# A change to a kernel

A Trainium2 kernel in Tile for eight cores. Each change is traced through the code before it is run; then its result is given, and at the end why.

## The inputs

From the reference program:

~~~python
kernel_name = 'mk_cond_seq_d2_seqx_r8_4e81e3'
~~~

The reference program's inputs, by name, type and shape, before any split over the cores:

~~~text
x: bfloat16 [2, 512, 144]
cond_1152: bfloat16 [2, 144]
L0_cond_w_adaln: bfloat16 [144, 864]
L0_cond_b_adaln: bfloat16 [864]
L0_cond_w_qkv: bfloat16 [144, 432]
L0_cond_b_qkv: bfloat16 [432]
L0_cond_w_proj: bfloat16 [144, 144]
L0_cond_b_proj: bfloat16 [144]
L0_cond_w_gate: bfloat16 [144, 4]
L0_cond_w1: bfloat16 [4, 144, 576]
L0_cond_b1: bfloat16 [4, 576]
L0_cond_w2: bfloat16 [4, 576, 144]
L0_cond_b2: bfloat16 [4, 144]
L1_cond_w_qkv: bfloat16 [144, 432]
L1_cond_b_qkv: bfloat16 [432]
L1_cond_w_proj: bfloat16 [144, 144]
L1_cond_b_proj: bfloat16 [144]
L1_cond_w_fc1: bfloat16 [144, 576]
L1_cond_b_fc1: bfloat16 [576]
L1_cond_w_fc2: bfloat16 [576, 144]
L1_cond_b_fc2: bfloat16 [144]
L1_cond_w_ada: bfloat16 [144, 864]
L1_cond_b_ada: bfloat16 [864]
~~~

## The kernel

This version passes the check below.

~~~python
import concourse.bass as bass
from concourse import mybir
from concourse.libnrt import (
    PhysicalAddress,
    get_dma_mask_from_physical,
    logical_to_physical_core_id,
)
from concourse.masks import make_identity
BF16 = mybir.dt.bfloat16
F16 = mybir.dt.float16
F32 = mybir.dt.float32
ALU = mybir.AluOpType
ACTF = mybir.ActivationFunctionType
AX = mybir.AxisListType
ENG = mybir.EngineType
C = 144
NTOK = 128
CA, CB = 128, 16
HC = C // 2
ROWS = (HC, HC + 1)
H, HD = 16, 9
PVH = 5
PA, PB = 14 * HD, 2 * HD
VW = H * (HD + 1)
E, HID = 4, 576
SCALE = float(HD) ** -0.5
EPS = 1e-6
EXP_SET = "natural_log_exp_and_others"
GELU_SET = "gelu_apprx_tanh_and_others"
def input_shard_spec():
    return {"x": ("core_a", None, None), "cond_1152": ("core_a", None)}
def _engines(src, dst, want, taken):
    free = get_dma_mask_from_physical(src, dst) & ~taken
    mine = [e for e in range(16) if free >> e & 1][:want]
    assert len(mine) == want
    return sum(1 << e for e in mine)
class _InOrder:
    def __init__(self, tc, eng):
        self._tc, self._eng = tc, eng
    def __getattr__(self, name):
        fn = getattr(self._eng, name)
        def call(*a, **k):
            ins = fn(*a, **k)
            self._tc.keep_in_program_order(ins)
            return ins
        return call
def kernel(tc, ins, outs):
    nc = tc.nc
    with (
        tc.tile_pool(name="sb", bufs=1) as sb,
        tc.tile_pool(name="wk", bufs=2) as wk,
        tc.tile_pool(name="pp", bufs=1, space=bass.MemoryType.PSUM) as pp,
    ):
        _Kernel(tc, nc, ins, outs[0], sb, wk, pp).run()
class _Kernel:
    def __init__(self, tc, nc, ins, out, sb, wk, pp):
        self.tc, self.nc, self.ins, self.out = tc, nc, ins, out
        self.sb, self.wk, self.pp = sb, wk, pp
        self.turn = {}
        self.V = _InOrder(tc, nc.vector)
        self.S = _InOrder(tc, nc.scalar)
        self.G = _InOrder(tc, nc.gpsimd)
        self.P = _InOrder(tc, nc.tensor)
    def T(self, name, shape, dt):
        return self.sb.tile(shape, dt, name=name, tag=name)
    BANKS = {"S": (0, 3), "M": (3, 1), "T": (4, 4)}
    def PS(self, tag, shape, dt, name):
        n = 1
        for d in shape[1:]:
            n *= d
        size = 2 if n * (2 if dt == F16 else 4) > 2048 else 1
        lo, num = self.BANKS[tag]
        at = -(-self.turn.get(tag, 0) // size) * size % num
        self.turn[tag] = at + size
        return self.pp.tile(shape, dt, tag=f"{tag}{at}_{size}_{name}", bufs=1, name=name, offset=(lo + at) * 2048)
    def mm2(self, dst, lhs, rhs):
        for c in range(2):
            self.P.matmul(dst, lhsT=lhs(c), rhs=rhs(c), start=c == 0, stop=c == 1)
    def mm2_first(self, tiles):
        for t in tiles:
            dst, lhs, rhs = t[0]
            self.P.matmul(dst, lhsT=lhs(0), rhs=rhs(0), start=True, stop=False)
        for t in tiles:
            dst, lhs, rhs = t[0]
            self.P.matmul(dst, lhsT=lhs(1), rhs=rhs(1), start=False, stop=True)
            for dst, lhs, rhs in t[1:]:
                self.mm2(dst, lhs, rhs)
    def warm(self, n):
        t = self.PS("S", [128, 512], F32, "warm")
        for _ in range(n):
            self.P.matmul(t[:], lhsT=self.zer[:, 0:128], rhs=self.zer[:], start=True, stop=True)
    def load_w(self, eng, t, w, b, cut=CA):
        eng.dma_start(out=t[0:cut, 0], in_=w[0:cut, :])
        eng.dma_start(out=t[0:C - cut, 1], in_=w[cut:C, :])
        if b is not None:
            eng.dma_start(out=t[C - cut:C - cut + 1, 1], in_=b[:].rearrange("(o n) -> o n", o=1))
    def load_ada(self, l, w, b):
        t = self.wada[l]
        self.nc.sync.dma_start(out=t[0:HC], in_=w[:, :].rearrange("(k p) n -> p k n", k=2))
        self.nc.sync.dma_start(out=t[HC:HC + 1, 1], in_=b[:].rearrange("(o n) -> o n", o=1))
    def transpose_z(self, z, zp, j):
        for c in range(2):
            self.P.transpose(out=zp[c][:, j * 128:(j + 1) * 128], in_=z[:, c * 128:(c + 1) * 128],
                             identity=self.ident[:])
    def modulation(self):
        mp = self.PS("T", [128, 4], F32, "modp")
        for i in range(4):
            lo = i // 2 * C + i % 2 * CA
            self.mm2(mp[:, i:i + 1], lambda c: self.wada[0][0:ROWS[c], c, lo:lo + 128],
                     lambda c: self.sc[0:ROWS[c], c:c + 1])
        for p in range(2):
            self.V.tensor_scalar(out=self.modT[:, 2 * p:2 * p + 2], in0=mp[:, 2 * p:2 * p + 2],
                                 scalar1=float(p), scalar2=None, op0=ALU.add)
    def scale_rows(self):
        sp = self.PS("S", [128, 3, C], F32, "scalep")
        for n, (l, p) in enumerate(((0, 4), (1, 1), (1, 4))):
            self.mm2(sp[:, n, :], lambda c: self.scb[0:ROWS[c], c, :],
                     lambda c: self.wada[l][0:ROWS[c], c, p * C:(p + 1) * C])
        return lambda: self.S.activation(self.srow[:], sp[:], ACTF.Identity, bias=self.one[:])
    def gate_rows(self, l, tag):
        self.gp = gp = self.PS(tag, [128, 2, C], F32, f"gatep{l}")
        for n, p in enumerate((2, 5)):
            self.mm2(gp[:, n, :], lambda c: self.scb[0:ROWS[c], c, :],
                     lambda c, p=p: self.wada[l][0:ROWS[c], c, p * C:(p + 1) * C])
    def gate_out(self, l):
        self.S.activation(self.gate[l][:], self.gp[:], ACTF.Copy)
    def fold_gate(self, pairs, gate):
        for d, s, (lo, hi) in pairs:
            shape = list(d.shape)
            gb = gate[lo:hi, :]
            for _ in range(len(shape) - 2):
                gb = gb.unsqueeze(1)
            self.G.tensor_tensor(out=d, in0=s, in1=gb.to_broadcast(shape), op=ALU.mult)
    def modulate(self, dst, zp):
        m = self.modT
        self.V.tensor_scalar(out=dst[0], in0=zp[0], scalar1=m[:, 2:3],
                             scalar2=m[:, 0:1], op0=ALU.mult, op1=ALU.add)
        self.S.activation(dst[1], zp[1], ACTF.Identity,
                          scale=m[0:CB, 3:4], bias=m[0:CB, 1:2])
    def rstd(self, rs, var):
        self.S.activation(rs, var, ACTF.Ln, bias=self.eps[:])
        self.S.activation(rs, rs, ACTF.Exp, scale=-0.5)
    def ln_apply(self, dst, src, mean, rs):
        self.V.tensor_scalar(out=dst, in0=src, scalar1=mean, scalar2=rs, op0=ALU.subtract, op1=ALU.mult)
    def ln_one(self, xt, l, shift, row, nm, dst, then_gelu):
        V = self.V
        st = self.wk.tile([128, 6], F32, name=f"st{nm}", tag="st1")
        mv = self.wk.tile([128, 2], F32, name=f"mv{nm}", tag="mv1")
        rs = self.wk.tile([128, 1], F32, name=f"rs{nm}", tag="rs1")
        V.bn_stats(st[:], xt)
        V.bn_aggr(mv[:], st[:])
        self.rstd(rs[:], mv[:, 1:2])
        if then_gelu:
            self.S.preload_act_table_set(GELU_SET)
        z = self.zpad[0]
        V.scalar_tensor_tensor(out=z[:, 0:C], in0=xt, scalar=mv[:, 0:1], in1=self.srow[:, row, :],
                               op0=ALU.subtract, op1=ALU.mult)
        dg = self.wk.tile([128, 128], F16, name=f"dg{nm}", tag="dg1")
        V.tensor_scalar(out=dg[:], in0=self.ident[:], scalar1=rs[:], scalar2=None, op0=ALU.mult)
        zp = [self.PS("S", [128, 128], F32, f"zp{nm}{c}") for c in range(2)]
        for c in range(2):
            lo = shift * C + c * CA
            for k in range(2):
                self.P.matmul(zp[c][:], lhsT=self.wada[l][0:ROWS[k], k, lo:lo + 128],
                              rhs=self.scb[0:ROWS[k], k, :], start=k == 0, stop=False)
        for c in range(2):
            self.P.matmul(zp[c][:], lhsT=z[:, c * 128:(c + 1) * 128], rhs=dg[:], start=False, stop=True)
        if then_gelu:
            self.warm(1)
        V.tensor_copy(out=dst[0], in_=zp[0][:])
        if then_gelu:
            V.tensor_copy(out=dst[1], in_=zp[1][0:CB, :])
        else:
            self.S.activation(dst[1], zp[1][0:CB, :], ACTF.Copy)
    def attention(self, l, rhs_q, rhs_k, lhs_v, late=lambda: None):
        P, V, S, G, PS = self.P, self.V, self.S, self.G, self.PS
        q4, qT, kT, vt, mpad, qA = self.q4, self.qT, self.kT, self.vt, self.mpad, self.qA
        tps, pts = {}, {}
        def wcols(w, c, g):
            return w[:, c, 4 * g:4 * g + 4, :].rearrange("p h d -> p (h d)")
        def mm_keys(dst, g, lo, hi):
            self.mm2(dst, lambda c: wcols(self.wkp, c, g), lambda c: rhs_k(c, lo, hi))
        def first_keys(lo, hi, on_act):
            kp = PS("S", [128, hi - lo], F32, f"kp{l}_0_{lo}")
            mm_keys(kp[:], 0, lo, hi)
            if on_act:
                S.activation(kT[:, 0, lo:hi], kp[:], ACTF.Copy)
            else:
                V.tensor_copy(out=kT[:, 0, lo:hi], in_=kp[:])
        def queries0():
            qp0 = PS("T", [128, 128], F32, f"qpa{l}")
            self.mm2(qp0[:], lambda c: wcols(self.wqp, c, 0), rhs_q)
            for i in (0, 2):
                V.tensor_tensor(out=q4[:, 0, i:i + 2], in0=qp0[:].unsqueeze(1).to_broadcast([128, 2, 128]),
                                in1=self.bmask[:, i:i + 2].unsqueeze(2).to_broadcast([128, 2, 128]), op=ALU.mult)
        def queries(tag):
            qp = PS(tag, [128, 3, 128], F32, f"qpb{l}")
            for g in range(1, 4):
                self.mm2(qp[:, g - 1, :], lambda c: wcols(self.wqp, c, g), rhs_q)
            S.activation(qT[:, 1:4, :], qp[:], ACTF.Copy)
            for i in range(4):
                r = slice(32 * i, 32 * i + 32)
                G.tensor_copy(out=q4[r, 1:4, i, :], in_=qT[r, 1:4, :])
        vp = None
        def values(js):
            for j in js:
                self.mm2(vp[:, j // 2, (j % 2) * VW:(j % 2 + 1) * VW], lambda c: lhs_v(c, j),
                         lambda c: self.wvp[:, c].rearrange("p h d -> p (h d)"))
        def values_out():
            S.activation(vt[:, :, 0:H, :].rearrange("p (a j) h d -> p a j (h d)", a=2),
                         vp[:, :, 0:2 * VW].rearrange("p a (j x) -> p a j x", j=2), ACTF.Copy)
        if l == 0:
            first_keys(0, 256, True)
            self.gate_rows(0, "T")
            queries0()
            first_keys(256, 512, True)
            queries("S")
            self.gate_out(0)
            vp = PS("T", [128, 2, 512], F32, f"vp{l}")
            values((0, 1))
            self.after_strips()
        else:
            queries0()
            queries("T")
            self.gate_rows(1, "M")
            self.gate_out(1)
            vp = PS("T", [128, 2, 512], F32, f"vp{l}")
            values((0,))
            first_keys(0, 128, True)
            k23 = PS("T", [128, 2, 512], F32, f"kp{l}_23")
            for g in (2, 3):
                mm_keys(k23[:, g - 2, 0:128], g, 0, 128)
            yield
            first_keys(128, 384, True)
            first_keys(384, 512, False)
            k1 = PS("S", [128, 512], F32, f"kp{l}_1")
            mm_keys(k1[:], 1, 0, 512)
            S.activation(kT[:, 1, :], k1[:], ACTF.Copy)
        om = None
        def score(u, k):
            g, i = u // 2, 2 * (u % 2) + k
            sp = PS("S", [128, 512], F32, f"s{l}_{u}_{k}")
            P.matmul(sp[:], lhsT=q4[:, g, i, :], rhs=kT[:, g, :], start=True, stop=True)
            V.tensor_reduce(out=mpad[:, u, 32 * i:32 * i + 1], in_=sp[:], axis=AX.X, op=ALU.max)
        def sub_max(u, qp=None):
            g, lo = u // 2, 64 * (u % 2)
            if qp is None:
                qp = om[:, 256:384] if u < 6 else PS("S", [128, 128], F32, f"qp{l}_{u}")
            if g == 0:
                for i in (lo // 32, lo // 32 + 1):
                    P.matmul(qp[:], lhsT=self.ident[:], rhs=q4[:, 0, i, :], start=i == lo // 32, stop=False)
            else:
                P.matmul(qp[:], lhsT=self.ident[:], rhs=qT[:, g, :], start=True, stop=False)
            P.matmul(qp[:], lhsT=mpad[:, u, :], rhs=self.ident[:], start=False, stop=True)
            if u < 7:
                S.activation(qA[lo:lo + 64, g, :], qp[lo:lo + 64, :], ACTF.Copy)
            else:
                V.tensor_copy(out=qA[lo:lo + 64, g, :], in_=qp[lo:lo + 64, :])
        def logits(u):
            g = u // 2
            tp = PS("T", [128, 2, 4, 128], F32, f"t{l}_{u}")
            for c in range(4):
                for k in range(2):
                    i = 2 * (u % 2) + k
                    r = slice(32 * i, 32 * i + 32)
                    P.matmul(tp[:, k, c, :], lhsT=kT[r, g, c * 128:(c + 1) * 128], rhs=qA[r, g, :],
                             start=True, stop=True)
            tps[u] = tp
        def exp(u, ks=(0, 1)):
            if u not in pts:
                pts[u] = self.wk.tile([128, 2, 4, 128], F16, name=f"p{l}_{u}", tag="pt", bufs=8)
            a, b = ks[0], ks[-1] + 1
            S.activation(pts[u][:, a:b], tps[u][:, a:b], ACTF.Exp, scale=SCALE)
        def pv(u):
            for k in range(2):
                h = 2 * u + k
                dst = opsum[:, h:h + PVH, :] if u < 7 else last[:, k:k + PVH, :]
                for c in range(4):
                    P.matmul(dst, lhsT=pts[u][:, k, c, :], rhs=vt[:, c, h:h + PVH, :], start=c == 0, stop=c == 3)
        score(0, 0)
        score(0, 1)
        if l == 0:
            k1 = PS("M", [128, 512], F32, f"kp{l}_1")
            mm_keys(k1[:], 1, 0, 512)
            S.activation(kT[:, 1, :], k1[:], ACTF.Copy)
            score(1, 0)
            values((2, 3))
            values_out()
            score(1, 1)
        else:
            values((1, 2, 3))
            values_out()
            score(1, 0)
            score(1, 1)
        if l == 0:
            k2 = PS("T", [128, 512], F32, f"kp{l}_2")
            mm_keys(k2[:], 2, 0, 512)
            qps = PS("T", [128, 2, 128], F32, "qp01")
            sub_max(0, qps[:, 0, :])
            S.activation(kT[:, 2, :], k2[:], ACTF.Copy)
            score(2, 0)
            score(2, 1)
            sub_max(1, qps[:, 1, :])
        else:
            om = PS("M", [128, 512], F32, f"om{l}")
            mm_keys(k23[:, 0, 128:], 2, 128, 512)
            sub_max(0)
            mm_keys(k23[:, 1, 128:], 3, 128, 512)
            S.activation(kT[:, 2:4, :], k23[:], ACTF.Copy)
            score(2, 0)
            score(2, 1)
        logits(0)
        for u in range(1, 8):
            if u == 1 and l == 0:
                exp(0)
                score(3, 0)
                k3 = PS("M", [128, 512], F32, f"kp{l}_3")
                mm_keys(k3[:], 3, 0, 512)
                S.activation(kT[:, 3, :], k3[:], ACTF.Copy)
                om = PS("M", [128, 512], F32, f"om{l}")
                score(3, 1)
                logits(1)
                continue
            sub_max(u)
            if u == 2:
                opsum = om[:, 0:(H + PVH - 1) * (HD + 1)].rearrange("p (h d) -> p h d", d=HD + 1)
            exp(u - 1)
            if u < 6:
                score(u + 2, 0)
                score(u + 2, 1)
            elif u == 6:
                pv(0)
            else:
                pv(1)
                pv(2)
            logits(u)
        exp(7, (0,))
        exp(7, (1,))
        for u in range(3, 7):
            pv(u)
        self.normalize(l, opsum, 0, 14)
        self.late_out = late()
        last = PS("S", [128, PVH + 1, HD + 1], F32, f"ol{l}")
        pv(7)
        self.normalize(l, last, 14, 16)
        self.warm(1)
        yield
    def normalize(self, l, src, lo, hi):
        n = hi - lo
        rcp = self.T(f"rcp{l}_{lo}", [128, n], F32)
        self.V.reciprocal(rcp[:], src[:, 0:n, HD])
        self.V.tensor_tensor(out=self.zpad[1][:, lo * HD:hi * HD].rearrange("p (h d) -> p h d", h=n),
                             in0=src[:, 0:n, 0:HD], in1=rcp[:].unsqueeze(2).to_broadcast([128, n, HD]),
                             op=ALU.mult)
    def attn_out(self, l, wp, after_proj, res_pe):
        V, S, P, PS = self.V, self.S, self.P, self.PS
        o = self.zpad[1]
        oa = PS("T", [128, 128], F16, f"oTa{l}")
        ob = PS("T", [128, 128], F16, f"oTb{l}")
        yp = PS("T", [128, C], F32, f"y{l}")
        P.transpose(out=oa[0:PA, :], in_=o[:, 0:PA], identity=self.ident[:])
        S.activation(self.oT[0:PA, 0, :], oa[0:PA, :], ACTF.Copy)
        for n, r in enumerate(res_pe):
            P.matmul(yp[:], lhsT=self.ident[:], rhs=r, start=n == 0, stop=False)
        P.transpose(out=ob[0:PB, :], in_=o[:, PA:C], identity=self.ident[:])
        V.tensor_copy(out=self.oT[0:PB, 1, :], in_=ob[0:PB, :])
        P.matmul(yp[:], lhsT=self.oT[0:PA, 0, :], rhs=wp[0:PA, 0, :], start=False, stop=False)
        P.matmul(yp[:], lhsT=self.oT[:, 1, :], rhs=wp[:, 1, :], start=False, stop=True)
        after_proj()
        return yp
    def run(self):
        tc, nc, ins, T, PS = self.tc, self.nc, self.ins, self.T, self.PS
        V, S, G, P = self.V, self.S, self.G, self.P
        sy = nc.sync
        S.preload_act_table_set(EXP_SET)
        pe_own = nc.tensor.partition_id() % 4
        xb = T("xb", [128, 4, C], BF16)
        sy.dma_start(out=xb[:], in_=ins["x"][0, :, :].rearrange("(p j) c -> p j c", j=4))
        self.eps = T("eps", [128, 1], F32)
        self.zer = T("zer", [128, 512], BF16)
        cond = T("cond", [HC, 2], BF16)
        V.memset(self.eps[:], EPS)
        cv = ins["cond_1152"][0, :]
        for k, eng in ((0, S), (1, G)):
            eng.dma_start(out=cond[:, k:k + 1], in_=cv[k * HC:(k + 1) * HC].rearrange("(p o) -> p o", o=1))
        self.wada = [T(f"wada{l}", [HC + 1, 2, 6 * C], BF16) for l in range(2)]
        V.memset(self.zer[:], 0.0)
        self.warm(5)
        self.load_ada(0, ins["L0_cond_w_adaln"], ins["L0_cond_b_adaln"])
        wqkv = [T(f"wqkv{l}", [128, 2, 3 * C], BF16) for l in range(2)]
        S.dma_start(out=wqkv[0][:, 0], in_=ins["L0_cond_w_qkv"][0:CA, :])
        G.dma_start(out=wqkv[0][0:CB, 1], in_=ins["L0_cond_w_qkv"][CA:C, :])
        G.dma_start(out=wqkv[0][CB:CB + 1, 1], in_=ins["L0_cond_b_qkv"][:].rearrange("(o n) -> o n", o=1))
        self.sc = sc = T("c_silu", [HC + 1, 2], F16)
        wqp = T("wqp", [128, 2, H, 32], F16)
        wkp = T("wkp", [128, 2, H, 32], F16)
        wvp = T("wvp", [128, 2, H, HD + 1], F16)
        hT0 = T("hT0", [128, 2, 512], F16)
        V.memset(wqp[:], 0.0)
        V.memset(wkp[:], 0.0)
        V.memset(wvp[:], 0.0)
        V.memset(hT0[:, 1, :], 0.0)
        V.memset(sc[:], 1.0)
        self.ident = T("ident", [128, 128], F16)
        G.memset(self.ident[:], 0.0)
        tc.keep_in_program_order(nc.gpsimd.affine_select(
            out=self.ident[:], in_=self.ident[:], pattern=[[-1, 128]], base=0, channel_multiplier=1,
            compare_op=ALU.not_equal, fill=1.0))
        G.memset(hT0[0:32, 1, :], 1.0)
        self.bmask = T("bmask", [128, 4], F16)
        G.memset(self.bmask[:], 0.0)
        for i in range(4):
            G.memset(self.bmask[32 * i:32 * i + 32, i:i + 1], 1.0)
        self.zpad = [T(f"zpad{i}", [128, 256], F16) for i in range(4)]
        for z in self.zpad:
            V.memset(z[:, C:256], 0.0)
        self.modT = T("modT", [128, 4], F32)
        self.srow = T("srow", [128, 3, C], F32)
        self.one = T("one", [128, 1], F32)
        G.memset(self.one[:], 1.0)
        self.gate = [T(f"gate{l}", [128, 2, C], F32) for l in range(2)]
        self.scb = T("c_bcast", [HC + 1, 2, 128], F16)
        def prep(l, dst, base, at):
            w = wqkv[l][:, :, base * C:(base + 1) * C].rearrange("p k (h d) -> p k h d", d=HD)
            G.tensor_copy(out=dst[:, 0, :, at:at + HD], in_=w[:, 0])
            G.tensor_copy(out=dst[0:CB + 1, 1, :, at:at + HD], in_=w[0:CB + 1, 1])
        one = T("brow", [32, 1], F32)
        G.memset(one[:], 1.0)
        tc.keep_in_program_order(nc.gpsimd.affine_select(
            out=one[:], in_=one[:], pattern=[[0, 1]], base=-CB, channel_multiplier=1,
            compare_op=ALU.is_equal, fill=0.0))
        G.tensor_scalar(out=wkp[0:32, 1, :, 0:1].rearrange("p h o -> p (h o)"),
                        in0=one[:].to_broadcast([32, H]), scalar1=-1.0, scalar2=None, op0=ALU.mult)
        G.tensor_copy(out=wvp[0:32, 1, :, HD:HD + 1].rearrange("p h o -> p (h o)"),
                      in_=one[:].to_broadcast([32, H]))
        st = T("st0", [128, 4, 6], F32)
        mv = T("mv0", [128, 4, 2], F32)
        rs = T("rs0", [128, 4], F32)
        ex = T("c_ex", [HC, 2], F32)
        S.activation(ex[:], cond[:], ACTF.Exp, scale=-1.0)
        V.bn_stats(st[:, 0, :], xb[:, 0, :])
        V.bn_stats(st[:, 1, :], xb[:, 1, :])
        V.bn_aggr(mv[:, 0, :], st[:, 0, :])
        V.tensor_scalar(out=ex[:], in0=ex[:], scalar1=1.0, scalar2=None, op0=ALU.add)
        V.bn_aggr(mv[:, 1, :], st[:, 1, :])
        self.rstd(rs[:, 0:2], mv[:, 0:2, 1])
        V.bn_stats(st[:, 2, :], xb[:, 2, :])
        V.reciprocal(ex[:], ex[:])
        V.bn_stats(st[:, 3, :], xb[:, 3, :])
        V.tensor_tensor(out=sc[0:HC, :], in0=cond[:], in1=ex[:], op=ALU.mult)
        V.bn_aggr(mv[:, 2, :], st[:, 2, :])
        V.bn_aggr(mv[:, 3, :], st[:, 3, :])
        self.rstd(rs[:, 2:4], mv[:, 2:4, 1])
        for j in range(2):
            self.ln_apply(self.zpad[j][:, 0:C], xb[:, j, :], mv[:, j, 0:1], rs[:, j:j + 1])
        self.modulation()
        for j in range(2, 4):
            self.ln_apply(self.zpad[j][:, 0:C], xb[:, j, :], mv[:, j, 0:1], rs[:, j:j + 1])
        prep(0, wqp, 0, 1)
        prep(0, wkp, 1, 1)
        G.tensor_copy(out=self.scb[:], in_=sc[:].unsqueeze(2).to_broadcast([HC + 1, 2, 128]))
        prep(0, wvp, 2, 0)
        self.mpad = T("mpad", [128, 8, 128], F16)
        G.memset(self.mpad[:].bitcast(F32), 0.0)
        self.q4 = T("q4", [128, 4, 4, 128], F16)
        G.memset(self.q4[:, 1:4].bitcast(F32), 0.0)
        zp = [[PS("S" if c else "T", [128, 256], F16, f"zp0_{i}{c}") for c in range(2)] for i in range(2)]
        for i in range(2):
            for j in range(2):
                self.transpose_z(self.zpad[2 * i + j], zp[i], j)
            cs = slice(i * 256, (i + 1) * 256)
            self.modulate((hT0[:, 0, cs], hT0[0:CB, 1, cs]), (zp[i][0][:], zp[i][1][0:CB, :]))
        self.turn["T"] += 1
        xown = T("xown", [128, C], BF16)
        pid = nc.sync.partition_id()
        sy.dma_start(out=xown[:],
                     in_=ins["x"][0, bass.ds((pid % 4) * 128, 128), :].rearrange("(p j) c -> j p c", j=4))
        wproj = [T(f"wproj{l}", [128, 2, C], BF16) for l in range(2)]
        self.load_w(sy, wproj[0], ins["L0_cond_w_proj"], ins["L0_cond_b_proj"], PA)
        wgate = T("wgate", [128, 2, E], BF16)
        w1 = T("w1", [128, 2, E, HID], BF16)
        w1d = ins["L0_cond_w1"]
        sy.dma_start(out=w1[:, 0], in_=w1d[:, 0:CA, :].rearrange("e c h -> c e h"))
        w2 = T("w2", [128, E, 5, C], BF16)
        w2d = ins["L0_cond_w2"]
        for e in range(E):
            sy.dma_start(out=w2[:, e, 0:4, :], in_=w2d[e, 0:512, :].rearrange("(k p) c -> p k c", p=128))
        sy.dma_start(out=w2[64:128, :, 4, :], in_=w2d[:, 512:576, :].rearrange("e p c -> p e c"))
        sy.dma_start(out=w2[0:1, :, 4, :], in_=ins["L0_cond_b2"][:, :].rearrange("(o e) c -> o e c", o=1))
        self.load_w(sy, wqkv[1], ins["L1_cond_w_qkv"], ins["L1_cond_b_qkv"])
        self.load_w(sy, wproj[1], ins["L1_cond_w_proj"], ins["L1_cond_b_proj"], PA)
        wf1 = T("wf1", [128, 2, HID], BF16)
        wf2 = T("wf2", [128, 5, C], BF16)
        wf2d = ins["L1_cond_w_fc2"]
        sy.dma_start(out=wf2[:, 0:4, :], in_=wf2d[0:512, :].rearrange("(k p) c -> p k c", p=128))
        sy.dma_start(out=wf2[64:128, 4, :], in_=wf2d[512:576, :])
        sy.dma_start(out=wf2[0:1, 4, :], in_=ins["L1_cond_b_fc2"][:].rearrange("(o c) -> o c", o=1))
        def late_loads():
            G.memset(wgate[:], 0.0)
            G.memset(w1[:, 1].bitcast(F32), 0.0)
            G.memset(wf1[:, 1].bitcast(F32), 0.0)
            self.load_w(sy, wgate, ins["L0_cond_w_gate"], None)
            sy.dma_start(out=w1[0:CB, 1], in_=w1d[:, CA:C, :].rearrange("e c h -> c e h"))
            sy.dma_start(out=w1[CB:CB + 1, 1], in_=ins["L0_cond_b1"][:, :].rearrange("(o e) h -> o e h", o=1))
            self.load_ada(1, ins["L1_cond_w_ada"], ins["L1_cond_b_ada"])
            self.load_w(sy, wf1, ins["L1_cond_w_fc1"], ins["L1_cond_b_fc1"])
        self.qT = T("qT", [128, 4, 128], F16)
        self.kT = T("kT", [128, 4, 512], F16)
        self.vt = T("vt", [128, 4, H + PVH - 1, HD + 1], F16)
        G.memset(self.vt[:, :, H:, :], 0.0)
        self.qA = T("qA", [128, 4, 128], F16)
        self.oT = T("oT", [128, 2, 128], F16)
        self.wqp, self.wkp, self.wvp = wqp, wkp, wvp
        own = hT0[:].rearrange("p c (j t) -> p c j t", j=4)
        at0 = self.attention(0, lambda c: own[:, c, :, bass.ds(pe_own * 32, 32)],
                             lambda c, lo, hi: hT0[:, c, lo:hi],
                             lambda c, j: hT0[:, c, j * 128:(j + 1) * 128],
                             late=self.scale_rows)
        self.after_strips = late_loads
        next(at0)
        G.memset(self.oT[:, 1, :], 0.0)
        G.memset(self.oT[0:32, 1, :], 1.0)
        wpf = [T(f"wpf{l}", [128, 2, C], F16) for l in range(2)]
        for l in range(2):
            G.memset(wpf[l][:, 1, :], 0.0)
        w2f = T("w2f", [128, E, 5, C], F16)
        G.memset(w2f[0:64, :, 4, :], 0.0)
        wf2f = T("wf2f", [128, 5, C], F16)
        G.memset(wf2f[0:64, 4, :], 0.0)
        hm = T("hm", [128, E, 5, 128], F16)
        hf_ = T("hf", [128, 5, 128], F16)
        G.memset(hm[0:64, :, 4, :], 0.0)
        G.memset(hm[0:1, :, 4, :], 1.0)
        G.memset(hf_[0:64, 4, :], 0.0)
        G.memset(hf_[0:1, 4, :], 1.0)
        hTm = T("hTm", [128, 2, 128], F16)
        G.memset(hTm[:, 1, :], 0.0)
        G.memset(hTm[0:32, 1, :], 1.0)
        hT1 = T("hT1", [128, 4, 2, 128], F16)
        G.memset(hT1[:, :, 1, :], 0.0)
        G.memset(hT1[0:32, :, 1, :], 1.0)
        oall = T("oall", [128, 2, 4, C], BF16)
        G.memset(oall[:], 0.0)
        def proj_pairs(l):
            return ((wpf[l][0:PA, 0, :], wproj[l][0:PA, 0, :], (0, PA)),
                    (wpf[l][0:PB + 1, 1, :], wproj[l][0:PB + 1, 1, :], (0, PB + 1)))
        self.fold_gate(proj_pairs(0), self.gate[0][:, 0, :])
        self.fold_gate([(w2f[:, e, 0:4, :], w2[:, e, 0:4, :], (0, 128)) for e in range(E)]
                       + [(w2f[lo:hi, :, 4, :], w2[lo:hi, :, 4, :], (lo, hi)) for lo, hi in ((64, 128), (0, 1))], self.gate[0][:, 1, :])
        prep(1, wqp, 0, 1)
        prep(1, wkp, 1, 1)
        prep(1, wvp, 2, 0)
        with tc.collective(replica_groups=[list(range(8))], shared_outs=[hT1[:], oall[:]], sems=3) as cc:
            self.rest(cc, xown, wpf, w1, w2f, wgate, wf1, wf2f, hm, hf_, hTm, hT1, oall, proj_pairs, wf2)
    def rest(self, cc, xown, wpf, w1, w2f, wgate, wf1, wf2f, hm, hf_, hTm, hT1, oall,
             proj_pairs, wf2):
        tc, nc, T, PS = self.tc, self.nc, self.T, self.PS
        V, S, G, P = self.V, self.S, self.G, self.P
        sem_h, sem_near, sem_far = cc.sems
        x1 = T("x1", [128, C], F32)
        def after_proj():
            self.late_out()
            self.warm(4)
        yp = self.attn_out(0, wpf[0], after_proj, (xown[:],))
        self.ln_one(yp[:], 0, 3, 0, "m", (hTm[:, 0, :], hTm[0:CB, 1, :]), True)
        def block(dst, w, lo):
            return dst, (lambda c: w[:, c, lo:lo + 128]), (lambda c: hTm[:, c, :])
        def hidden_tile(w, nm, k0=0, k1=4, tag="S"):
            p = PS(tag, [128, k1 - k0, 128], F32, f"h{nm}{k0}")
            return p, [block(p[:, k - k0, :], w, k * 128) for k in range(k0, k1)]
        def hidden(dst, w, nm, k0=0, k1=4, tag="S"):
            p, blocks = hidden_tile(w, nm, k0, k1, tag)
            for b in blocks:
                self.mm2(*b)
            gelu(dst[:, k0:k1, :], p[:])
        def gelu(dst, src):
            S.activation(dst, src, ACTF.Gelu_apprx_tanh)
        S.activation(x1[:], yp[:], ACTF.Copy)
        lg = T("lg", [128, 8], F32)
        V.memset(lg[:], -3.0e38)
        lp = PS("T", [128, E], F32, "lp")
        rp = PS("T", [128, E, 128], F32, "hrem")
        pa, ba = hidden_tile(w1[:, :, 0, :], "m0", 0, 2)
        pb, bb = hidden_tile(w1[:, :, 0, :], "m0", 2, 4)
        self.mm2_first([[(lp[:], lambda c: hTm[:, c, :], lambda c: wgate[:, c, :])], ba, bb,
                        [block(rp[:, e, :], w1[:, :, e, :], HID - 128) for e in range(E)]])
        gelu(hm[:, 0, 0:2, :], pa[:])
        gelu(hm[:, 0, 2:4, :], pb[:])
        V.tensor_copy(out=lg[:, 0:E], in_=lp[:])
        top = T("top", [128, 8], F32)
        V.max(out=top[:], in_=lg[:])
        nmid = T("nmid", [128, 1], F32)
        V.tensor_scalar(out=nmid[:], in0=top[:, 0:1], scalar1=top[:, 1:2], scalar2=-0.5, op0=ALU.add, op1=ALU.mult)
        msk = T("msk", [128, E], F32)
        V.tensor_scalar(out=msk[:], in0=lg[:, 0:E], scalar1=top[:, 1:2], scalar2=0.5, op0=ALU.is_ge, op1=ALU.mult)
        th = T("th", [128, E], F32)
        S.activation(th[:], lg[:, 0:E], ACTF.Tanh, bias=nmid[:])
        gelu(hm[64:128, :, 4, :], rp[64:128])
        hidden(hm[:, 1, 0:4, :], w1[:, :, 1, :], "m1")
        hidden(hm[:, 2, 0:4, :], w1[:, :, 2, :], "m2", tag="M")
        cw = T("cw", [128, E], F32)
        V.scalar_tensor_tensor(out=cw[:], in0=th[:], scalar=1.0, in1=msk[:], op0=ALU.add, op1=ALU.mult)
        x2 = T("x2", [128, C], F32)
        acc = [x1]
        def expert(e):
            ep = PS("T", [128, C], F32, f"ep{e}")
            for n, k in enumerate((4, 0, 1, 2, 3)):
                P.matmul(ep[:], lhsT=hm[:, e, k, :], rhs=w2f[:, e, k, :], start=n == 0, stop=n == 4)
            V.scalar_tensor_tensor(out=x2[:], in0=ep[:], scalar=cw[:, e:e + 1], in1=acc[0][:], op0=ALU.mult, op1=ALU.add)
            acc[0] = x2
        expert(0)
        expert(1)
        hidden(hm[:, 3, 0:4, :], w1[:, :, 3, :], "m3", 0, 2)
        hidden(hm[:, 3, 0:4, :], w1[:, :, 3, :], "m3", 2, 4)
        S.preload_act_table_set(EXP_SET)
        expert(2)
        expert(3)
        self.warm(6)
        self.ln_one(x2[:], 1, 0, 1, "a", (hT1[:, 0, 0, :], hT1[0:CB, 0, 1, :]), False)
        for arm in tc.SwitchCoreId([ENG.Pool]):
            me = arm.pa.phys
            chip = me - me % 8
            taken, transfers = 0, []
            for d in (1, 2, 3):
                pd = chip + ((me % 8) ^ d)
                m = _engines(me, pd, 5, taken)
                taken |= m
                pa = PhysicalAddress.from_phys(pd)
                transfers.append(bass.RemoteDMATransfer(
                    dma_engine_mask=m,
                    pieces=[([src], [bass.Dst(dst, rid=arm.pa.rid, pnc=pa.pnc, write_sem=sem_h.sem)])
                            for src, dst in ((hT1[:, 0, 0, :], hT1[:, d, 0, :]),
                                             (hT1[0:CB, 0, 1, :], hT1[0:CB, d, 1, :]))]))
            cc.remote_dma_fused(transfers)
        at1 = self.attention(1, lambda c: hT1[:, 0, c, :],
                             lambda c, lo, hi: hT1[:, lo // 128:hi // 128, c, :],
                             lambda c, j: hT1[:, j, c, :],
                             late=lambda: None)
        next(at1)
        self.warm(2)
        cc.wait_inc(sem_h, 15, acquire=[hT1[:, 1:4]])
        next(at1)
        self.fold_gate(proj_pairs(1), self.gate[1][:, 0, :])
        self.fold_gate([(wf2f[:, 0:4, :], wf2[:, 0:4, :], (0, 128))]
                       + [(wf2f[lo:hi, 4, :], wf2[lo:hi, 4, :], (lo, hi)) for lo, hi in ((64, 128), (0, 1))],
                       self.gate[1][:, 1, :])
        xhi = T("xhi", [128, C], F16)
        xlo = T("xlo", [128, C], F16)
        G.tensor_copy(out=xhi[:], in_=x2[:])
        G.tensor_tensor(out=xlo[:], in0=x2[:], in1=xhi[:], op=ALU.subtract)
        x3 = T("x3", [128, C], F32)
        yp = self.attn_out(1, wpf[1], lambda: self.warm(4), (xhi[:], xlo[:]))
        self.ln_one(yp[:], 1, 3, 2, "f", (hTm[:, 0, :], hTm[0:CB, 1, :]), True)
        pa, ba = hidden_tile(wf1, "f", 0, 2)
        pb, bb = hidden_tile(wf1, "f", 2, 4)
        rp = PS("T", [128, 128], F32, "frem")
        self.mm2_first([ba, [block(rp[:], wf1, HID - 128)], bb])
        gelu(hf_[:, 0:2, :], pa[:])
        gelu(hf_[64:128, 4, :], rp[64:128])
        gelu(hf_[:, 2:4, :], pb[:])
        V.tensor_copy(out=x3[:], in_=yp[:])
        fp = PS("T", [128, C], F32, "fp")
        for n, k in enumerate((4, 0, 1, 2, 3)):
            P.matmul(fp[:], lhsT=hf_[:, k, :], rhs=wf2f[:, k, :], start=n == 0, stop=n == 4)
        xo = T("xo", [128, C], BF16)
        V.tensor_tensor(out=xo[:], in0=fp[:], in1=x3[:], op=ALU.add)
        for arm in tc.SwitchCoreId([ENG.Pool]):
            me = arm.pa.phys
            rank = arm.logical % 8
            root = logical_to_physical_core_id(arm.logical - rank, arm.node_id_4, trn_type="TRN2")
            assert root // 8 == me // 8
            if rank == 0:
                for j in range(4):
                    nc.gpsimd.tensor_copy(out=oall[0:32, 0, j, :], in_=xo[32 * j:32 * j + 32, :])
                cc.wait_inc(sem_near, 3 * 8, acquire=[oall[:, 0]])
                cc.wait_inc(sem_far, 4 * 8, acquire=[oall[:, 1]])
            else:
                pa = PhysicalAddress.from_phys(root)
                r = rank % 4
                sem_out = sem_far if rank // 4 else sem_near
                cc.remote_dma_fused([bass.RemoteDMATransfer(
                    dma_engine_mask=_engines(me, root, 8, 0),
                    pieces=[([xo[32 * j:32 * j + 32, :]],
                             [bass.Dst(oall[32 * r:32 * r + 32, rank // 4, j, :], rid=arm.pa.rid, pnc=pa.pnc,
                                       write_sem=sem_out.sem)]) for j in range(4)])])
        for b, eng in ((0, nc.sync), (1, nc.scalar)):
            eng.dma_start(out=self.out[b].rearrange("(p j) c -> p (j c)", j=4),
                          in_=oall[:, b].rearrange("p j c -> p (j c)"))
~~~

## The check

Each version is built for the chip and then run in the instruction-level simulator with its race detector on. The run must end, and the outputs must be finite and agree with the reference within bounds. A version can fail by a data race, a semaphore race, a deadlock, NaN or inf, wrong values, a read of memory that it has not written, or a refusal by the build. The simulator fills memory that was never written with NaN and refuses most reads of bytes that still belong to an earlier tile. Tile gives a tile its slot at its first write; tiles of one tag take their slots in the order in which the code first writes them, while other ready work may be reordered; a deadlock over slots is found when the kernel is built.

## Change 1, to the kernel above

~~~diff
--- before.py
+++ after.py
@@ -180,19 +180,20 @@
             return w[:, c, 4 * g:4 * g + 4, :].rearrange("p h d -> p (h d)")
         def mm_keys(dst, g, lo, hi):
             self.mm2(dst, lambda c: wcols(self.wkp, c, g), lambda c: rhs_k(c, lo, hi))
-        def first_keys(lo, hi, on_act):
+        def first_keys(lo, hi, on_act=True):
             kp = PS("S", [128, hi - lo], F32, f"kp{l}_0_{lo}")
-            mm_keys(kp[:], 0, lo, hi)
-            if on_act:
-                S.activation(kT[:, 0, lo:hi], kp[:], ACTF.Copy)
-            else:
-                V.tensor_copy(out=kT[:, 0, lo:hi], in_=kp[:])
+            dst = kT[:, 0, lo:hi]
+            return ((kp[:], lambda c: wcols(self.wkp, c, 0), lambda c: rhs_k(c, lo, hi)),
+                    (lambda: S.activation(dst, kp[:], ACTF.Copy)) if on_act else
+                    (lambda: V.tensor_copy(out=dst, in_=kp[:])))
         def queries0():
             qp0 = PS("T", [128, 128], F32, f"qpa{l}")
-            self.mm2(qp0[:], lambda c: wcols(self.wqp, c, 0), rhs_q)
-            for i in (0, 2):
-                V.tensor_tensor(out=q4[:, 0, i:i + 2], in0=qp0[:].unsqueeze(1).to_broadcast([128, 2, 128]),
-                                in1=self.bmask[:, i:i + 2].unsqueeze(2).to_broadcast([128, 2, 128]), op=ALU.mult)
+            def out():
+                for lo, hi in ((0, 1), (1, 2), (2, 4)):
+                    n = hi - lo
+                    V.tensor_tensor(out=q4[:, 0, lo:hi], in0=qp0[:].unsqueeze(1).to_broadcast([128, n, 128]),
+                                    in1=self.bmask[:, lo:hi].unsqueeze(2).to_broadcast([128, n, 128]), op=ALU.mult)
+            return (qp0[:], lambda c: wcols(self.wqp, c, 0), rhs_q), out
         def queries(tag):
             qp = PS(tag, [128, 3, 128], F32, f"qpb{l}")
             for g in range(1, 4):
@@ -201,6 +202,8 @@
             for i in range(4):
                 r = slice(32 * i, 32 * i + 32)
                 G.tensor_copy(out=q4[r, 1:4, i, :], in_=qT[r, 1:4, :])
+        def part_score(sp, lo, hi):
+            P.matmul(sp[:, lo:hi], lhsT=q4[:, 0, 0, :], rhs=kT[:, 0, lo:hi], start=True, stop=True)
         vp = None
         def values(js):
             for j in js:
@@ -210,37 +213,51 @@
             S.activation(vt[:, :, 0:H, :].rearrange("p (a j) h d -> p a j (h d)", a=2),
                          vp[:, :, 0:2 * VW].rearrange("p a (j x) -> p a j x", j=2), ACTF.Copy)
         if l == 0:
-            first_keys(0, 256, True)
+            mm, out = first_keys(0, 256)
+            self.mm2(*mm)
+            out()
             self.gate_rows(0, "T")
-            queries0()
-            first_keys(256, 512, True)
+            mk, k_out = first_keys(256, 512)
+            mq, q_out = queries0()
+            self.mm2_first([[mk], [mq]])
+            k_out()
+            q_out()
             queries("S")
             self.gate_out(0)
             vp = PS("T", [128, 2, 512], F32, f"vp{l}")
             values((0, 1))
             self.after_strips()
         else:
-            queries0()
+            mm, out = queries0()
+            self.mm2(*mm)
+            out()
             queries("T")
             self.gate_rows(1, "M")
             self.gate_out(1)
             vp = PS("T", [128, 2, 512], F32, f"vp{l}")
             values((0,))
-            first_keys(0, 128, True)
+            mm, out = first_keys(0, 128)
+            self.mm2(*mm)
+            out()
             k23 = PS("T", [128, 2, 512], F32, f"kp{l}_23")
             for g in (2, 3):
                 mm_keys(k23[:, g - 2, 0:128], g, 0, 128)
+            s00 = PS("S", [128, 512], F32, f"s{l}_0_0")
+            part_score(s00, 0, 128)
             yield
-            first_keys(128, 384, True)
-            first_keys(384, 512, False)
-            k1 = PS("S", [128, 512], F32, f"kp{l}_1")
+            for part in ((128, 384, True), (384, 512, False)):
+                mm, out = first_keys(*part)
+                self.mm2(*mm)
+                out()
+            k1 = PS("M", [128, 512], F32, f"kp{l}_1")
             mm_keys(k1[:], 1, 0, 512)
             S.activation(kT[:, 1, :], k1[:], ACTF.Copy)
         om = None
-        def score(u, k):
+        def score(u, k, sp=None):
             g, i = u // 2, 2 * (u % 2) + k
-            sp = PS("S", [128, 512], F32, f"s{l}_{u}_{k}")
-            P.matmul(sp[:], lhsT=q4[:, g, i, :], rhs=kT[:, g, :], start=True, stop=True)
+            if sp is None:
+                sp = PS("S", [128, 512], F32, f"s{l}_{u}_{k}")
+                P.matmul(sp[:], lhsT=q4[:, g, i, :], rhs=kT[:, g, :], start=True, stop=True)
             V.tensor_reduce(out=mpad[:, u, 32 * i:32 * i + 1], in_=sp[:], axis=AX.X, op=ALU.max)
         def sub_max(u, qp=None):
             g, lo = u // 2, 64 * (u % 2)
@@ -277,7 +294,12 @@
                 dst = opsum[:, h:h + PVH, :] if u < 7 else last[:, k:k + PVH, :]
                 for c in range(4):
                     P.matmul(dst, lhsT=pts[u][:, k, c, :], rhs=vt[:, c, h:h + PVH, :], start=c == 0, stop=c == 3)
-        score(0, 0)
+        if l == 0:
+            score(0, 0)
+        else:
+            part_score(s00, 128, 384)
+            part_score(s00, 384, 512)
+            score(0, 0, s00)
         score(0, 1)
         if l == 0:
             k1 = PS("M", [128, 512], F32, f"kp{l}_1")
~~~

### Trace

1. The diff, hunk by hunk.
 - `first_keys` now allocates its `PS("S", ...)` tile and returns an operand triple and a closure that copies into `kT[:, 0, lo:hi]`. `queries0` does the same with its `PS("T", ...)` tile, and its multiply is split into three pieces of widths 1, 1 and 2.
 - `part_score` is new: one matmul of `q4[:, 0, 0, :]` against `kT[:, 0, lo:hi]` into columns `lo:hi` of a given tile.
 - Layer 0: keys 256 to 512 and queries 0 are issued interleaved through `mm2_first`.
 - Layer 1: `s00` is allocated under "S" before the `yield` and gets columns 0 to 128. After the `yield` the two key parts run as before, and `k1` moves from "S" to "M".
 - `score` takes an optional ready tile. Layer 1 finishes `s00` with two more `part_score` calls, then reduces it.

2. Call shapes. `self.mm2(*mm)` unpacks three values, matching `mm2(self, dst, lhs, rhs)`. `self.mm2_first([[mk], [mq]])` reads `t[0]` as a triple, and `t[1:]` is empty. The closures bind `kp`, `dst` and `qp0` inside their own call, so reassigning `mm` and `out` in the loop changes nothing. This closes.

3. The split multiply. Do the pieces cover `q4[:, 0, 0:4]`? The pairs (0,1), (1,2), (2,4) give n = 1, 1, 2, so all four are written. `in0` is the only PSUM input and `bmask` is SBUF, within the Trainium skill's PSUM rule of at most one tensor input from PSUM for a VectorE instruction. All operands start at partition 0. This closes.

4. Layer 0 interleave. `mm2_first` issues start for `mk`, start for `mq`, then stop for `mk` and stop for `mq`. Can one start wipe the other group's written-bits? A start clears only its own 2 KiB bank. `mk` is in "S" (banks 0 to 2) and `mq` in "T" (banks 4 to 7), so the two open groups cannot share a bank. The order of "T" allocations is still `gatep0`, `qpa0`, then `vp0`, and "S" order is still the two key tiles, then `qpb0`. This closes with no change to the rotation.

5. Partial scores as an accumulation. Three matmuls write columns 0:128, 128:384 and 384:512 of `s00`, each with `start=True, stop=True`. A later start clears bits over the bank but leaves data, and no column gets a second matmul of the group. The earlier columns remain readable by VectorE, provided nothing else writes that bank. First reads: `q4[:, 0, 0, :]` comes from `out()` of `queries0`, and `kT[:, 0, 0:128]` from `out()` of `first_keys(0, 128)`, both earlier in the code. The numbers are sound if the bank is held.

6. Is the bank held? `BANKS` gives "S" `(0, 3)`, so `num` is 3. In `PS`, `at` is the turn rounded up to `size`, modulo 3, and the turn becomes `at + size`. Every "S" tile concerned has size 1: `s00` is 512 × 4 = 2048 bytes, which is not above 2048; `warm` is the same; the key tiles are 128, 256 and 128 columns. Each allocation therefore steps one bank on.

7. Counting the layer 1 "S" allocations by hand, with `first_keys(0, 128)` at bank a:
 - `kp1_0_0`: a.
 - `s00`: a + 1.
 - `yield`; then `rest` runs `self.warm(2)`, which makes one `PS("S", ...)` tile: a + 2.
 - `next(at1)`; `first_keys(128, 384)`: a + 3, which is a.
 - `first_keys(384, 512)`: a + 4, which is a + 1.
 `queries0`, `queries("T")`, `vp` and `k23` use "T", and `gate_rows(1, "M")` uses "M", so none of them shifts this count. Whatever a is, the tile `kp1_0_384` is placed at the byte offset of `s00`.

8. Is `s00` finished by then? Its accesses in code order are `part_score(s00, 0, 128)` before the `yield`, then `part_score(s00, 128, 384)`, `part_score(s00, 384, 512)` and the reduce in `score(0, 0, s00)`. The last three come after `first_keys(384, 512)` has been issued and copied out. So `s00` is live, with its first write done and its last read outstanding, when the code first writes `kp1_0_384`.

9. What follows. A tile's release depends on all of its accessors, and a tile takes its place at its first write.
 - The first write of `kp1_0_384` is a matmul in `mm2`. It needs the bank that `s00` holds, hence the release of `s00`.
 - That release needs `part_score(s00, 384, 512)`.
 - That matmul reads `kT[:, 0, 384:512]`, which `V.tensor_copy(out=dst, in_=kp[:])` writes from `kp1_0_384`.
 - The copy needs the matmuls into `kp1_0_384`.
 The cycle is closed by data. It is closed again by the queue order: `self.P` calls `keep_in_program_order`, so the key matmul stands ahead of the two later `part_score` matmuls on TensorE. No reordering of other work breaks it.

10. Could distinct tags hide the overlap? `s00` and `kp1_0_384` each have their own tag with `bufs=1`, but `offset=(lo + at) * 2048` pins the address, and two live tiles cannot hold the same bank. If the allocator let it through, `kp1_0_384`, 128 columns from the bank's start, would overwrite precisely columns 0:128 of `s00`. That would be another fault, not a pass. With slots granted only on release, the wait is what is met first.

11. The move of `k1` to "M". That single bank holds `gatep1`, then `kp1_1`, then `om1`. `gate_out(1)` reads `gatep1` before `k1` is written. The copy into `kT[:, 1, :]` ends `k1` before `om` has its first write in `sub_max(0)`. No accessor of `gatep1` or `k1` needs a later "M" tile, so this rotation closes. Moving `k1` takes one allocation off "S" after `kp1_0_384`, which is too late to avoid the meeting in step 7.

12. Weighing. The layer 0 interleave, the split multiply, the partial matmul flags and the `k1` move all hold. The fault is the lifetime of `s00`: three further "S" allocations, one of them the `warm` outside the generator, come back to its bank while it awaits data from the third. The cycle does not depend on timing or on the core, so the forecast is a slot deadlock reported when the kernel is built, before any value is computed.

Verdict before the run: it deadlocks (chance of passing: 4 in 100).

### Result

The version deadlocked.

~~~text
concourse.bass_interp.DeadlockException: Deadlock detected!
Tile kp1_0_384_1351 (needed by I-1352, InstMatmult from kernel.py::43) is waiting for a slot of tag 'S1_1_kp1_0_384' of pool 'pp' (bufs=1); live tiles on the bytes of that tag's free slots: s1_0_0_1341.
If tiles on the same bytes must be live at the same time, give one of them other bytes, for example with offset= or a larger ring window.
Core 0, ins I-1353, InstMatmult from kernel.py::43 deadlocked waiting for instruction I-1352, InstMatmult from kernel.py::43 to start in instruction I-1353
Core 0, ins I-1354, InstTensorCopy from kernel.py::43 deadlocked waiting for instruction I-1353, InstMatmult from kernel.py::43 to complete in instruction I-1354
Core 0, ins I-1361, InstTensorReduce from kernel.py::43 deadlocked waiting for instruction I-1359, InstMatmult from /opt
~~~

## Trying a fix

Step 7 found this. `kp1_0_384` waits for slot `S1_1_kp1_0_384`, whose bytes `s1_0_0` (`s00`) holds. I-1352 is likely that key group's first matmul; I-1353 waits for it, I-1354 (the TensorCopy) for I-1353. The repair must step the ring over the live bank.

~~~diff
--- before.py
+++ after.py
@@ -246,8 +246,11 @@
             part_score(s00, 0, 128)
             yield
-            for part in ((128, 384, True), (384, 512, False)):
-                mm, out = first_keys(*part)
-                self.mm2(*mm)
-                out()
+            mm, out = first_keys(128, 384)
+            self.mm2(*mm)
+            out()
+            self.turn["S"] += 1
+            mm, out = first_keys(384, 512, False)
+            self.mm2(*mm)
+            out()
             k1 = PS("M", [128, 512], F32, f"kp{l}_1")
             mm_keys(k1[:], 1, 0, 512)
~~~

With `s00` at a + 1, `warm` takes a + 2, `kp1_0_128` takes a, and the skip puts `kp1_0_384` at a + 2, where only `warm` stood. `score(0, 1)` then takes a, and `score(1, 0)` meets a + 1 after the reduce of `s00`. No extra bank is used, and the later scores keep the passing kernel's phase. The remaining risk is a fault in the partial matmuls or the "M" move that the deadlock hid, which looks small. Chance of passing: 92 in 100.

The patched version passed the check.

The pass confirms that stepping the ring over the bank of `s00` removes the deadlock; the patched version was not run on a chip. The patch cures the fault and gives up no part of the change: `kp1_0_384` only takes the bank of `warm`, whose matmuls already stand ahead of it on TensorE. Stepping the ring over the live bank is not the only repair: `kp1_0_384` could also go in "M", after `gate_out(1)` has read `gatep1`, with `k1` following it there. That version was not run.

## Why change 1 failed

The rule, that live tiles may not share bytes, stands in the message; tags of their own do not lift it once `offset=` pins the address. In layer 1 of the kernel before the change, `score(0, 0)` allocated its tile after the key copies out of "S", so no score tile lived across them.

On a chip. The build stops while the instructions are being ordered, so no program exists and nothing reaches a chip.

The trace in hindsight. Steps 6 to 9 decided it, and they hold on a recount; the message names the same pair of tiles. Step 10 said that distinct tags with `bufs=1` could not let two live tiles share a bank, and weighed the other case too; the message bears the first out, since it speaks of live tiles on the bytes of the tag's slots. The trace named no second fault. Its closures on the interleave, the split multiply, the partial matmuls and the move of `k1` to "M" agree with the pass of the patched version, which keeps all those lines.

To carry over. When a change keeps a tile live across later allocations from a rotating set of pinned banks, count every allocation until its last read, including helpers such as `warm` called outside the generator. Then check whether any remaining use of the holder must wait for the tile that comes back to that bank, through data or through an engine's kept program order.
